# A change to a kernel

A Trainium2 kernel in raw Bass. Each change is traced through the code before it is run; then its result is given, and at the end why.

## The inputs

From the reference program:

~~~python
kernel_name = 'mk_seq_preln_d2_jaxref_r4_711fb6'
~~~

The reference program's inputs, by name, type and shape:

~~~text
L0_attn_x: float32 [4, 1024, 256]
L0_attn_W_attn: float32 [256, 768]
L0_attn_b_attn: float32 [768]
L0_attn_W_proj: float32 [256, 256]
L0_attn_b_proj: float32 [256]
L0_ffn_wqkv: float32 [2, 256, 1536]
L0_ffn_q_scale: float32 [2, 64]
L0_ffn_k_scale: float32 [2, 64]
L0_ffn_wo: float32 [2, 512, 256]
L0_ffn_ln_g: float32 [2, 256]
L0_ffn_ln_b: float32 [2, 256]
L0_ffn_w1: float32 [2, 256, 1364]
L0_ffn_b1: float32 [2, 1364]
L0_ffn_w2: float32 [2, 682, 256]
L0_ffn_b2: float32 [2, 256]
L1_attn_W_in: float32 [256, 1024]
L1_attn_conv_w: float32 [4, 512]
L1_attn_conv_b: float32 [512]
L1_attn_W_x: float32 [512, 48]
L1_attn_W_dt: float32 [16, 512]
L1_attn_b_dt: float32 [512]
L1_attn_A_log: float32 [512, 16]
L1_attn_D: float32 [512]
L1_attn_W_out: float32 [512, 256]
L1_ffn_w_router: float32 [256, 32]
L1_ffn_w_gate: float32 [32, 256, 256]
L1_ffn_w_up: float32 [32, 256, 256]
L1_ffn_w_down: float32 [32, 256, 256]
~~~

## The kernel

This version passes the check below. Parts that the changes do not touch are left out, as marked.

~~~python
from contextlib import ExitStack
from itertools import accumulate
import numpy as np
import concourse.bass as bass
from concourse import mybir
from concourse.alu_op_type import AluOpType as ALU
ACT = mybir.ActivationFunctionType
AX = mybir.AxisListType
F32 = mybir.dt.float32
BF16 = mybir.dt.bfloat16
I32 = mybir.dt.int32
U32 = mybir.dt.uint32
P = 128
SEQS, SEQ, DIM = 4, 1024, 256
TOKENS = SEQS * SEQ
TILES = TOKENS // P
CHUNK = 512
# ... lines 18 to 25 left out
NEG = -1e30
class Count:
    def __init__(self, sem, n, unroll=2, ahead=2):
        self.sem, self.n, self.unroll, self.ahead = sem, n, unroll, ahead
# ... lines 30 to 35 left out
class Transfers:
# ... lines 37 to 39 left out
        for sem in self.sems:
            eng.sem_inc(sem, self.n)
    def done(self, i, u, k=None):
        return self.sems[u], i * self.n + (self.n + (self.n if k is None else 16 * k))
    def before(self, i, u):
        return self.sems[u], i * self.n + self.n
class Pool_:
# ... lines 47 to 52 left out
    def sb(self, name, shape, dt=F32):
        return self.ctx.enter_context(self.nc.sbuf_tensor(f"{self.tag}_{name}", shape, dt))
    def ps(self, name, shape, dt=F32):
        return self.ctx.enter_context(self.nc.psum_tensor(f"{self.tag}_{name}", shape, dt))
    def sem(self, name):
        self.sems.append(self.nc.alloc_semaphore(f"{self.tag}_{name}"))
        return self.sems[-1]
    def transfers(self, name, n=1):
        return Transfers(self.sem(name + "_even"), self.sem(name + "_odd"), n)
    def count(self, name, n, unroll=2, ahead=2):
        return Count(self.sem(name), n, unroll, ahead)
# ... lines 64 to 94 left out
        self.sp, self.passed = sp, passed
    def wait_ge(self, sem, value):
        self.sp.wait_ge(sem, value)
        self.sp.sem_inc(self.passed, 1)
# ... lines 99 to 128 left out
def phase_qkv(nc, T):
    with ExitStack() as ctx:
# ... lines 131 to 133 left out
        ident = a.sb("ident", [P, P])
# ... lines 135 to 160 left out
        turned = a.sem("turned")
# ... lines 162 to 172 left out
        def reached(eng, sem, value):
            if value > 0:
                eng.wait_ge(sem, value)
# ... lines 176 to 296 left out
        def _(pe):
            def turn(c):
                pe.wait_ge(xn_ready, c + 1)
                reached(pe, xT_ready, c)
                for k in range(KD):
                    for t in range(CT):
                        last = nc.tensor.transpose(pT[:, k, t * P:(t + 1) * P], xn[:, c % 2, t, k * P:(k + 1) * P],
                                                   ident[:, :])
                last.then_inc(turned, 1)
# ... lines 306 to 352 left out
def phase_attention(nc, T):
    with ExitStack() as ctx:
# ... lines 355 to 359 left out
        NM, NE = len(max_units), len(exp_units)
# ... lines 361 to 374 left out
        turned = {g: n for n, (kind, g, half) in enumerate(stream) if kind == "turn" and half == 1}
        ident = a.sb("ident", [P, P])
# ... lines 377 to 398 left out
        fixed = a.sem("fixed")
# ... lines 400 to 408 left out
        weighted = a.sem("weighted")
# ... lines 410 to 416 left out
        def reached(eng, sem, value):
            if value > 0:
                eng.wait_ge(sem, value)
# ... lines 420 to 422 left out
        def beside(g, e):
            before = max_target(g, e - 1) if e else (max_target(g - 1, NE - 1) if g else NM)
# ... lines 425 to 502 left out
        def _(dve):
# ... lines 504 to 534 left out
            def take(f):
                dve.wait_ge(weighted, steps_done(f))
# ... lines 537 to 561 left out
        def _(act):
            for n, (kind, g, at) in enumerate(stream):
                act.wait_ge(scored_T, n + 1)
                if kind == "turn":
                    if g >= 2:
                        act.wait_ge(q_shifted, 64 * (g - 1))
                    nc.scalar.copy(shift_rows[:, g % 2, at, :], p_exp[:, n % SCORES, :]).then_inc(exped, 1)
# ... lines 569 to 579 left out
        def _(pe):
            pe.wait_ge(cast, 1)
            pe.wait_ge(fixed, 32)
# ... lines 583 to 597 left out
            def turn(n, g, half):
                pe.wait_ge(shift_ready, g + 1)
                reached(pe, exped, n - SCORES + 1)
                for t in range(4):
                    last = nc.tensor.matmul(p_exp[:, n % SCORES, t * P:(t + 1) * P], shift[:, g % 2, 4 * half + t, :],
                                            ident_b[:, :], start=True, stop=True)
                last.then_inc(scored_T, 1)
# ... lines 605 to 618 left out
            def weigh(g, step):
                Q, kb, _ = exp_units[GH * step]
                u = g % SETS
                skip = width(Q, kb)
                if step == 0:
                    pe.wait_ge(v_ready, g + 1)
                if kb == 0:
                    reached(pe, taken, 2 * g + Q - 1)
                pe.wait_ge(exped, place[g, GH * step + GH - 1] + 1)
                for h in range(GH):
                    x = NE * g + GH * step + h
                    last = nc.tensor.matmul(p_acc[32 * h:32 * h + 32, Q, skip:512], v[:, u, kb, h, :],
                                            probs[:, x % PROBS, skip:512], start=kb == 0, stop=kb == 4 * Q + 3,
                                            tile_position=(0, 32 * h))
                last.then_inc(weighted, 1)
# ... lines 634 to 646 left out
def phase_project(nc, T):
    with ExitStack() as ctx:
# ... lines 649 to 657 left out
        fixed = a.sem("fixed")
# ... lines 659 to 669 left out
        def _(sp):
# ... lines 671 to 673 left out
            sp.dma_start(w[:, :, :], T["w_proj"].rearrange("(k p) n -> p k n", p=P)).then_inc(fixed, 16)
            for t in range(CT):
                sp.dma_start(bias[:, t, :], T["b_proj"].rearrange("(a n) -> a n", a=1).broadcast_to([P, DIM])
                             ).then_inc(fixed, 16)
# ... lines 678 to 696 left out
            for u in range(2):
                sp.wait_ge(*x1_stored.done(pairs - 1, u))
                sp.wait_ge(*z_stored.done(pairs - 1, u))
            sp.wait_ge(first_row, 16)
        @block.gpsimd
        def _(pool):
            gate = Gate(pool, a.sem("pool_passed"))
            biased.prime(pool)
            pool.wait_ge(fixed, 16 * 5)
            with pool.Fori(0, pairs) as i:
                for u in range(2):
                    gate.wait_ge(*loaded.done(i, u))
# ... lines 709 to 711 left out
        def _(dve):
# ... lines 713 to 715 left out
            with dve.Fori(0, pairs) as i:
                for u in range(2):
                    dve.wait_ge(biased.sem, biased.of(i, u, 1))
                    dve.wait_ge(product.sem, product.of(i, u, 1))
                    dve.wait_ge(*x1_stored.before(i, u))
# ... lines 721 to 725 left out
                    dve.wait_ge(*z_stored.before(i, u))
# ... lines 727 to 737 left out
        def _(pe):
            product.prime(pe)
            pe.wait_ge(fixed, 16 * 5)
            with pe.Fori(0, pairs) as i:
                for u in range(2):
                    pe.wait_ge(*loaded.done(i, u))
# ... lines 744 to 749 left out
LH, LD, WIN = 8, 64, 128
INNER = LH * LD
HALF_D = LD // 2
def rope_tables():
# ... lines 754 to 758 left out
    scale = base[None] ** ((t[:, None] - SEQ // 2) / (WIN // 2))
# ... lines 760 to 763 left out
    before = np.where(np.arange(P)[None] < np.arange(P)[:, None], NEG, 0.0)
# ... lines 765 to 770 left out
def phase_window(nc, T, layer):
    with ExitStack() as ctx:
# ... lines 773 to 775 left out
        ident = a.sb("ident", [P, P])
# ... lines 777 to 785 left out
        before = a.sb("before", [P, 4, P])
# ... lines 787 to 812 left out
        p_y = scores[:, 0:2, :, :].rearrange("p a b c -> p (a b c)")
# ... lines 814 to 849 left out
        weighted = a.sem("weighted")
# ... lines 851 to 857 left out
        def reached(eng, sem, value):
            if value > 0:
                eng.wait_ge(sem, value)
# ... lines 861 to 865 left out
        def _(sp):
            def load(i):
# ... lines 868 to 871 left out
                if starts(i) and i:
                    sp.dma_start(before[1:P, u, :], T["z"][tok + 1:tok + P, P:DIM]).then_inc(loaded[u], 16)
                    sp.dma_start(before[0:1, u, :], T["zeros"][0:1, 0:P]).then_inc(loaded[u], 16)
                else:
                    sp.dma_start(before[:, u, :], T["z"][tok:tok + P, P:DIM]).then_inc(loaded[u], 16)
            sp.dma_start(ident[:, :], T["ident"][:, :]).then_inc(ident_loaded, 16)
# ... lines 878 to 894 left out
        def _(pool):
# ... lines 896 to 913 left out
            def rotated(i):
# ... lines 915 to 921 left out
                nc.gpsimd.tensor_tensor(qr[:, :, :], qka[:, 0, :, :], qkb[:, 0, :, :], ALU.add).then_inc(q_rotated, 1)
# ... lines 923 to 925 left out
                nc.gpsimd.tensor_scalar(rq[:, u, :], rnorm[:, u, 0, :], 1e12, 8.0, ALU.min, ALU.mult).then_inc(rq_ready, 1)
# ... lines 927 to 929 left out
        def _(dve):
            def norms(i):
                dve.wait_ge(squared, i + 1)
                nc.vector.tensor_reduce(norm2[:, i % 2, :], square[:, :, :], AX.X, ALU.add).then_inc(norm_ready, 1)
            def rotate(i, between=None):
# ... lines 935 to 947 left out
                nc.vector.tensor_tensor(qkb[:, :, :, hi], qk[:, :, :, lo], table(1, hi), ALU.mult).then_inc(qab_ready, 1)
# ... lines 949 to 951 left out
            def scale(i):
# ... lines 953 to 955 left out
                nc.vector.tensor_tensor(kr[:, :, :], ksum[:, :, :],
                                        rnorm[:, i % 2, 1, :].rearrange("p (h a) -> p h a", a=1)
                                        .broadcast_to([P, LH, LD]), ALU.mult).then_inc(k_rotated, 1)
# ... lines 959 to 971 left out
            def turned(i):
# ... lines 973 to 979 left out
            def divide(i):
                dve.wait_ge(weighted, i + 1)
# ... lines 982 to 985 left out
            def residual(i):
                dve.wait_ge(projected, i + 1)
                reached(dve, stored[i % 2], 16 * (i // 2))
                nc.vector.tensor_tensor(z1[:, i % 2, :], p_z, base[:, i % 4, :], ALU.add).then_inc(z1_ready, 1)
# ... lines 990 to 1006 left out
        def _(act):
            act.dma_start(wqkv[:, :, :], T["wqkv"][layer].rearrange("(k p) n -> p k n", p=P)).then_inc(wqkv_loaded, 16)
            for n, name in enumerate(("q_scale", "k_scale")):
                row = T[name][layer:layer + 1, :]
                act.dma_start(factor[:, 2 * n, :], row.broadcast_to([P, LD])).then_inc(rope_loaded, 16)
                for side in range(2):
                    here, other = side * HALF_D, (1 - side) * HALF_D
                    act.dma_start(factor[:, 2 * n + 1, here:here + HALF_D],
                                  row[:, other:other + HALF_D].broadcast_to([P, HALF_D])).then_inc(rope_loaded, 16)
            def put_hT(i):
                act.wait_ge(h_turned, i + 1)
                reached(act, v_done, i - 1)
                nc.scalar.copy(hT[:, i % 2, :, :].rearrange("p k n -> p (k n)"), p_h).then_inc(hT_ready, 1)
# ... lines 1020 to 1024 left out
            def put_v(i):
                act.wait_ge(v_done, i + 1)
                reached(act, weighted, i)
                nc.scalar.copy(v[:, i % 2, :], p_v[:, :]).then_inc(v_ready, 1)
# ... lines 1029 to 1048 left out
            def widen(i):
                act.wait_ge(inv_ready, i + 1)
                reached(act, inv_spread, i)
                nc.scalar.copy(inv_wide[:, :, :], inv[:, :].rearrange("p (h a) -> p h a", a=1)
                               .broadcast_to([P, LH, LD])).then_inc(wide_ready, 1)
            def put_invT(i):
                act.wait_ge(inv_spread, i + 1)
                reached(act, yT_ready, i)
                nc.scalar.copy(invT[:, :, :].rearrange("p t q -> p (t q)"), p_inv).then_inc(invT_ready, 1)
# ... lines 1058 to 1076 left out
        def _(pe):
            def turn_h(i):
# ... lines 1079 to 1082 left out
                nc.tensor.transpose(p_h[:, P:2 * P], before[:, i % 4, :], ident[:, :]).then_inc(h_turned, 1)
# ... lines 1084 to 1105 left out
            def score(i):
                pe.wait_ge(qkT_ready, i + 1)
                reached(pe, yT_ready, i)
                kind = 2 if starts(i) else i % 2
# ... lines 1110 to 1127 left out
            def weigh(i, half):
                if half == 0:
                    pe.wait_ge(pT_first, i + 1)
                    pe.wait_ge(v_ready, i + 1)
                else:
                    pe.wait_ge(pT_second, i + 1)
                for t in range(2 * half, 2 * half + 2):
                    for s in range(2):
                        for e in range(2):
                            n = 2 * t + e
                            last = nc.tensor.matmul(p_y[LD * e:LD * e + LD, t * P:(t + 1) * P],
                                                    v[:, s, n * LD:(n + 1) * LD], pT[:, place[n], s, :],
                                                    start=s == 0, stop=s == 1, tile_position=(0, LD * e))
                if half == 1:
                    last.then_inc(weighted, 1)
# ... lines 1143 to 1183 left out
def phase_feed_forward(nc, T, layer, last_layer):
    with ExitStack() as ctx:
        a = Pool_(nc, ctx, f"E{layer}")
        src, dst = T["z1"], T["x2"] if last_layer else T["z"]
# ... lines 1188 to 1190 left out
        ident = a.sb("ident", [P, P])
# ... lines 1192 to 1211 left out
        p_T = a.ps("p_T", [P, KD, CHUNK])
# ... lines 1213 to 1230 left out
        turned = a.sem("turned")
# ... lines 1232 to 1235 left out
        summed = a.sem("summed")
# ... lines 1237 to 1240 left out
        def reached(eng, sem, value):
            if value > 0:
                eng.wait_ge(sem, value)
# ... lines 1244 to 1249 left out
        def _(sp):
            col = lambda ap: ap.rearrange("(m p) -> p m", p=P)
            one = lambda ap: ap.rearrange("(p m) -> p m", m=1)
            tiles = lambda ap: ap.rearrange("(t p) d -> p t d", p=P)
            def load(i):
                u, tok = i % 2, i * CHUNK
                reached(sp, hn_ready, i - 1)
                sp.dma_start(h[:, u, :, 0:P], tiles(src[tok + 1:tok + 1 + CHUNK, 0:P])).then_inc(loaded[u], 16)
                if starts(i):
                    sp.dma_start(h[0:1, u, 0, P:DIM], T["zeros"][0:1, 0:P]).then_inc(loaded[u], 16)
                    sp.dma_start(h[1:P, u, 0, P:DIM], src[tok + 1:tok + P, P:DIM]).then_inc(loaded[u], 16)
                    sp.dma_start(h[:, u, 1:CT, P:DIM], tiles(src[tok + P:tok + CHUNK, P:DIM])).then_inc(loaded[u], 16)
                else:
                    sp.dma_start(h[:, u, :, P:DIM], tiles(src[tok:tok + CHUNK, P:DIM])).then_inc(loaded[u], 16)
            def load_rest(i):
                u, tok = i % 2, i * CHUNK
                reached(sp, z2_ready, i - 1)
                sp.dma_start(rest[:, u, :, :], tiles(src[tok + 1:tok + 1 + CHUNK, :])).then_inc(rest_loaded[u], 16)
                if last_layer:
                    sp.dma_start(x1[:, u, :, :], tiles(T["x1"][tok:tok + CHUNK, :])).then_inc(rest_loaded[u], 16)
            load(0)
            sp.dma_start(ident[:, :], T["ident"][:, :]).then_inc(ident_loaded, 16)
# ... lines 1272 to 1287 left out
            for t in range(CT):
                sp.dma_start(b2[:, t, :], T["b2"][layer:layer + 1, :].broadcast_to([P, DIM])).then_inc(b2_loaded, 16)
# ... lines 1290 to 1323 left out
        def _(dve):
# ... lines 1325 to 1342 left out
            def gate(i, m):
                cols = slice(0, CHUNK if m < FM - 1 else HALF)
                dve.wait_ge(gelu, FM * i + m + 1)
                nc.vector.scalar_tensor_tensor(act_out[:, i % 2, m, cols], p_ag[:, m % 2, 0, cols], b1[:, 0, m:m + 1],
                                               gated[:, m % 2, cols], ALU.add, ALU.mult).then_inc(act_ready, 1)
            def residual(i):
# ... lines 1349 to 1351 left out
                dve.wait_ge(summed, i + 1)
                nc.vector.tensor_tensor(z2[:, u, :, :], p_out[:, :, :], rest[:, u, :, :], ALU.add).then_inc(z2_ready, 1)
# ... lines 1354 to 1366 left out
        def _(act):
            def put_hT(i):
                act.wait_ge(turned, i + 1)
                reached(act, product, FM * (i - 1))
                for k in range(KD):
                    nc.scalar.activation(hT[:, i % 2, k, :], p_T[:, k, :], ACT.Identity, bias=shift[:, k:k + 1],
                                         scale=gain[:, k:k + 1]).then_inc(hT_ready, 1)
# ... lines 1374 to 1393 left out
        def _(pe):
            def turn(i):
                pe.wait_ge(hn_ready, i + 1)
                reached(pe, hT_ready, KD * i)
                for k in range(KD):
                    for t in range(CT):
                        last = nc.tensor.transpose(p_T[:, k, t * P:(t + 1) * P], hn[:, i % 2, t, k * P:(k + 1) * P],
                                                   ident[:, :])
                last.then_inc(turned, 1)
# ... lines 1403 to 1422 left out
            def reduce(i):
# ... lines 1424 to 1437 left out
                last.then_inc(summed, 1)
# ... lines 1439 to 1449 left out
XT = DI // P
NS, RANK = 16, DIM // 16
TAPS = 4
def phase_front(nc, T):
    with ExitStack() as ctx:
# ... lines 1455 to 1461 left out
        ident = a.sb("ident", [P, P])
# ... lines 1463 to 1480 left out
        xs = a.sb("xs", [P, 3, XT, CHUNK])
# ... lines 1482 to 1491 left out
        p_T = a.ps("p_T", [P, CHUNK])
# ... lines 1493 to 1505 left out
        turned = a.sem("turned")
# ... lines 1507 to 1527 left out
        def reached(eng, sem, value):
            if value > 0:
                eng.wait_ge(sem, value)
        def place(k):
            per = SEQ // CHUNK
# ... lines 1533 to 1544 left out
        def _(sp):
            rows = lambda ap: ap.rearrange("(m p) -> p m", p=P)
            tiles = lambda ap: ap.rearrange("(m p) n -> p m n", p=P)
# ... lines 1548 to 1555 left out
            sp.dma_start(ident[:, :], T["ident"][:, :]).then_inc(ident_loaded, 16)
# ... lines 1557 to 1563 left out
            sp.dma_start(w_x[:, :, :], tiles(T["w_x"])).then_inc(small_loaded, 16)
            for m in range(XT):
                sp.dma_start(w_dt[32 * m:32 * m + RANK, :], T["w_dt"][:, m * P:(m + 1) * P]).then_inc(small_loaded, 16)
            for k in range(K + 2):
# ... lines 1568 to 1576 left out
                if k < K:
# ... lines 1578 to 1580 left out
                    sp.dma_start(region("xs", k), xs[:, k % 3, :, :]).then_inc(xs_stored[k % 3], 16)
# ... lines 1582 to 1586 left out
            for u in range(2):
                for done in (z_stored, ndt_stored, ndu_stored):
                    sp.wait_ge(done[u], 16 * K // 2)
# ... lines 1590 to 1633 left out
        def _(dve):
# ... lines 1635 to 1644 left out
            def normalise(k):
                u = k % 2
                dve.wait_ge(rstd_ready, k + 1)
                reached(dve, turned, KD * k)
                for t in range(CT):
                    last = nc.vector.tensor_scalar(xn[:, t, :], x[:, u, t, :], mean_var[:, u, t, 0:1],
                                                   rstd[:, u, t:t + 1], ALU.subtract, ALU.mult)
# ... lines 1652 to 1657 left out
            def convolve(k):
# ... lines 1659 to 1661 left out
                for n, m in enumerate(ON_DVE):
                    nc.vector.tensor_scalar(conv[:, n, :], xin[:, b, m, at:at + CHUNK], conv_w[:, m, 0:1], None, ALU.mult)
                for j in range(1, TAPS):
                    dve.drain()
                    for n, m in enumerate(ON_DVE):
                        last = nc.vector.scalar_tensor_tensor(conv[:, n, :], xin[:, b, m, at + j:at + j + CHUNK],
                                                              conv_w[:, m, j:j + 1], conv[:, n, :], ALU.mult, ALU.add)
                last.then_inc(conv_ready, 1)
            def logs_first(k):
                dve.wait_ge(series_ready, k + 1)
                nc.vector.tensor_tensor(poly[:, :, :], poly[:, :, :], ex[:, :, :], ALU.mult)
                dve.drain()
                nc.vector.scalar_tensor_tensor(poly[:, :, :], poly[:, :, :], -0.5, ex[:, :, :], ALU.add, ALU.mult)
            def logs_second(k):
                dve.drain()
                nc.vector.scalar_tensor_tensor(poly[:, :, :], poly[:, :, :], 1.0, ex[:, :, :], ALU.add, ALU.mult)
# ... lines 1678 to 1704 left out
        def _(act):
            def put_xT(k):
                for c in range(KD):
                    act.wait_ge(turned, KD * k + c + 1)
                    reached(act, made, USES * (k - 2) + 2 * XT)
                    nc.scalar.copy(xT[:, k % 2, c, :], p_T[:, :]).then_inc(xT_ready, 1)
            def put_low(k):
# ... lines 1712 to 1714 left out
                nc.scalar.copy(low[:, k % 2, :], p_low[:, :]).then_inc(low_ready, 1)
# ... lines 1716 to 1721 left out
            def put_lin(k, pair):
# ... lines 1723 to 1725 left out
                for n in range(2):
                    m = 2 * pair + n
                    nc.scalar.activation(lin[:, k % 2, m, :], p_dt[:, n, :], ACT.Identity, bias=dt_b[:, m:m + 1], scale=-1.0
                                         ).then_inc(lin_ready, 1)
            def put_xs(k):
                reached(act, xs_stored[k % 3], 16 * (k // 3))
                reached(act, ndu_ready, k - 2)
                for n, m in enumerate(ON_PE):
                    use = USES * k + 2 * XT + n
                    act.wait_ge(made, use + 1)
                    nc.scalar.activation(xs[:, k % 3, m, :], p_o[:, use % BANKS, :], ACT.Silu, bias=conv_b[:, m:m + 1]
                                         ).then_inc(xs_ready, 1)
                act.wait_ge(conv_ready, k + 1)
                for n, m in enumerate(ON_DVE):
                    nc.scalar.activation(xs[:, k % 3, m, :], conv[:, n, :], ACT.Silu, bias=conv_b[:, m:m + 1]
                                         ).then_inc(xs_ready, 1)
            def logs(k):
# ... lines 1743 to 1746 left out
                nc.scalar.activation(ex[:, :, :], lg[:, :, :], ACT.Exp, scale=-1.0).then_inc(ex_ready, 1)
# ... lines 1748 to 1774 left out
        def _(pe):
            def turn(k):
                pe.wait_ge(xn_ready, k + 1)
                for c in range(KD):
                    reached(pe, xT_ready, KD * k + c)
                    for t in range(CT):
                        last = nc.tensor.transpose(p_T[:, t * P:(t + 1) * P], xn[:, t, c * P:(c + 1) * P], ident[:, :])
                    last.then_inc(turned, 1)
# ... lines 1783 to 1790 left out
            def convolve(k):
                _, b, at = place(k)
                for i, m in enumerate(ON_PE):
# ... lines 1794 to 1800 left out
            def lower(k):
                reached(pe, low_ready, k)
                for m in range(XT):
                    pe.wait_ge(xs_ready, XT * k + m + 1)
                    last = nc.tensor.matmul(p_low[:, :], w_low[:, m, :], xs[:, k % 3, m, :],
# ... lines 1806 to 1817 left out
            turn(0)
            pe.wait_ge(w_loaded, 16 * KD)
            for k in range(K + 1):
                if k < K:
                    for j in range(XT):
                        project(k, j)
                if k == 1:
                    pe.wait_ge(small_loaded, 16 * (TAPS + 3 + XT))
                if k >= 1:
                    lower(k - 1)
                if k < K:
                    project(k, XT)
                    project(k, XT + 1)
                if k >= 1:
                    raise_dt(k - 1, 0)
                if k < K:
                    project(k, XT + 2)
                    project(k, XT + 3)
                if k >= 1:
                    raise_dt(k - 1, 1)
                if k < K:
                    if k == 0:
                        pe.wait_ge(built, 1)
                    convolve(k)
                if k + 1 < K:
                    turn(k + 1)
SMALL = 1.0 / 64
def phase_scan(nc, T):
    with ExitStack() as ctx:
        a = Pool_(nc, ctx, "H")
# ... lines 1848 to 1856 stand in the diff
        rate = a.sb("rate", [P, XT, NS])
        skip = a.sb("skip", [P, XT])
        skip_diag = a.sb("skip_diag", [P, XT, P])
        ndt = a.sb("ndt", [P, 2, SEQ])
        ndu = a.sb("ndu", [P, 2, SEQ])
# ... lines 1862 to 1874 stand in the diff
        dt_loaded = [a.sem(f"dt_loaded_{b}") for b in range(2)]
        tail_loaded = [a.sem(f"tail_loaded_{b}") for b in range(2)]
        row_loaded = [a.sem(f"row_loaded_{s}") for s in range(NS)]
        decayed = a.sem("decayed")
        fed = a.sem("fed")
# ... lines 1880 to 1892 stand in the diff
            sp.dma_start(rate[:, :, :], T["a_log"].rearrange("(m p) s -> p m s", p=P)).then_inc(fixed, 16)
            sp.dma_start(skip[:, :], T["d"].rearrange("(m p) -> p m", p=P)).then_inc(fixed, 16)
            def rows(g):
                i, m = tiles[g]
                return slice(i * DI + m * P, i * DI + (m + 1) * P)
            def load_dt(g):
                reached(sp, scanned, NS * (g - 1))
                for dst, name in ((ndt, "ndt"), (ndu, "ndu")):
                    sp.dma_start(dst[:, g % 2, :], T[name][rows(g), :]).then_inc(dt_loaded[g % 2], 16)
            def load_tail(g):
                reached(sp, stored[g % 2], 16 * (g // 2))
                for dst, name in ((xs, "xs"), (sz, "sz")):
                    sp.dma_start(dst[:, g % 2, :], T[name][rows(g), :]).then_inc(tail_loaded[g % 2], 16)
            def load_row(i, s):
# ... lines 1907 to 1923 stand in the diff
            for g in range(len(tiles)):
                i, m = tiles[g]
                if g + 1 < len(tiles):
                    load_dt(g + 1)
                if g:
# ... lines 1929 to 1934 stand in the diff
            store(len(tiles) - 1)
            for b in range(2):
# ... lines 1937 to 1942 stand in the diff
            for n, (g, s) in enumerate(units):
# ... lines 1944 to 1952 stand in the diff
            for m in range(XT):
                nc.gpsimd.tensor_scalar(skip_diag[:, m, :], ident[:, :], skip[:, m:m + 1], None, ALU.mult)
            nc.gpsimd.tensor_scalar(minus[:, :], ident[:, :], -1.0, None, ALU.mult).then_inc(diag_ready, 1)
            def feeds(n):
                g, s = units[n]
                i, m = tiles[g]
# ... lines 1959 to 1982 stand in the diff
            def times_c(n):
                g, s = units[n]
# ... lines 1985 to 2046 stand in the diff
def phase_moe(nc, T):
    with ExitStack() as ctx:
        a = Pool_(nc, ctx, "I")
        K, XB, RING, XE, YR, YB = CHUNKS, 4, 10, 8, 4, 8
        REST = CAPACITY - P
        N = CT * EXPERTS
        ident = a.sb("ident", [P, P])
        upto = a.sb("upto", [P, P])
        ones = a.sb("ones", [P, P])
        spare = a.sb("spare", [P, TILES])
        w = a.sb("w", [P, XT, DIM])
        w_r = a.sb("w_r", [P, KD, EXPERTS])
        number = a.sb("number", [P, CT, EXPERTS])
        power = a.sb("power", [P, CT])
        stats = a.sb("stats", [P, CT, 6])
        mean_var = a.sb("mean_var", [P, 2, CT, 2])
        spread = a.sb("spread", [P, CT])
        rstd = a.sb("rstd", [P, 2, CT])
        ygT = a.sb("ygT", [P, 2, XT, CHUNK])
        x = a.sb("x", [P, 2, CT, DIM])
        x3 = a.sb("x3", [P, 2, CT, DIM])
        xt = a.sb("xt", [P, XB, CT, DIM])
        base = a.sb("base", [P, TILES, DIM])
        xT = a.sb("xT", [P, 2, KD, CHUNK])
        top = a.sb("top", [P, CT])
# ... lines 2072 to 2098 left out
        bank = a.ps("bank", [P, 8, 512])
        p_out = bank[:, 0:4, :].rearrange("p (u t) (s d) -> p u (t s) d", u=2, s=2)
        p_T = bank[:, 4:6, :]
# ... lines 2102 to 2106 left out
        p_y = bank[:, 6:8, :].rearrange("p u (s d) -> p u s d", s=2)
        fixed = a.sem("fixed")
# ... lines 2109 to 2121 left out
        turned = a.sem("turned")
# ... lines 2123 to 2144 left out
        def reached(eng, sem, value):
            if value > 0:
                eng.wait_ge(sem, value)
        @block.sync
        def _(sp):
            tiles = lambda ap: ap.rearrange("(t p) d -> p t d", p=P)
            halves = lambda ap: ap.rearrange("(k p) n -> p k n", p=P)
            def load(c):
                u, per = c % 2, SEQ // CHUNK
                row, at = c // per * DI, c % per * CHUNK
# ... lines 2155 to 2157 left out
                sp.dma_start(x[:, u, :, :], tiles(T["x2"][c * CHUNK:(c + 1) * CHUNK, :])).then_inc(x_loaded[u], 16)
            def load_weights(e):
                r = e % RING
                reached(sp, down, e - RING + 1)
                for dst, name in ((wg, "w_gate"), (wu, "w_up"), (wd, "w_down")):
                    sp.dma_start(dst[:, r, :, :], halves(T[name][e * DIM:(e + 1) * DIM, :])).then_inc(w_loaded[r], 16)
# ... lines 2164 to 2169 left out
            sp.dma_start(ident[:, :], T["ident"][:, :]).then_inc(fixed, 16)
            load(1)
            for t in range(CT):
                sp.dma_start(number[:, t, :], T["numbers"][:, :]).then_inc(fixed, 16)
            sp.dma_start(upto[:, :], T["upto"][:, :]).then_inc(fixed, 16)
            sp.dma_start(spare[:, :], T["spare"][:, :]).then_inc(fixed, 16)
# ... lines 2176 to 2189 left out
        def _(pool):
# ... lines 2191 to 2193 left out
            def inverse(c):
                pool.wait_ge(var_ready, c + 1)
                nc.gpsimd.tensor_scalar(spread[:, :], mean_var[:, c % 2, :, 1], EPS, None, ALU.add)
# ... lines 2197 to 2204 left out
            def sums(c):
                pool.wait_ge(xt_ready, c + 1)
                nc.gpsimd.tensor_tensor(base[:, c * CT:(c + 1) * CT, :], x3[:, c % 2, :, :], xt[:, c % XB, :, :], ALU.add
# ... lines 2208 to 2222 left out
        def _(dve):
            wide = lambda ap: ap.rearrange("p (t e) -> p t e", e=1).broadcast_to([P, CT, EXPERTS])
            def residual(c):
# ... lines 2226 to 2229 left out
                nc.vector.tensor_tensor(x3[:, u, :, :], p_out[:, u, :, :], x[:, u, :, :], ALU.add).then_inc(x3_ready, 1)
# ... lines 2231 to 2239 left out
            def normalise(c):
# ... lines 2241 to 2243 left out
                for t in range(CT):
                    last = nc.vector.tensor_scalar(xt[:, c % XB, t, :], x3[:, c % 2, t, :], mean_var[:, c % 2, t, 0:1],
                                                   rstd[:, c % 2, t:t + 1], ALU.subtract, ALU.mult)
# ... lines 2247 to 2304 left out
            def put_y(e):
# ... lines 2306 to 2309 left out
                nc.vector.tensor_copy(y[0:REST, b, 1, :], p_y[0:REST, u, 1, :]).then_inc(y_ready, 1)
            def combine(t):
                dve.wait_ge(fetched[t % YB], 16 * (t // YB + 1))
                nc.vector.scalar_tensor_tensor(base[:, t, :], fetched_y[:, t % YB, :], weight[:, t:t + 1], base[:, t, :],
                                               ALU.mult, ALU.add).then_inc(out_ready, 1)
            nc.vector.memset(carry[:, 0, :], 0.0)
            for c in range(K + 2):
# ... lines 2317 to 2319 left out
                if c == 1:
                    dve.wait_ge(fixed, 16 * (3 + CT))
# ... lines 2322 to 2340 left out
        def _(act):
# ... lines 2342 to 2349 left out
            def put_xT(c):
                act.wait_ge(turned, c + 1)
                reached(act, routed, c - 1)
                nc.scalar.copy(xT[:, c % 2, :, :], p_T).then_inc(xT_ready, 1)
# ... lines 2354 to 2376 left out
        def _(pe):
# ... lines 2378 to 2386 left out
            def turn(c):
                pe.wait_ge(xt_ready, c + 1)
                reached(pe, xT_ready, c)
                for k in range(KD):
                    for t in range(CT):
                        last = nc.tensor.transpose(p_T[:, k, t * P:(t + 1) * P], xt[:, c % XB, t, k * P:(k + 1) * P],
                                                   ident[:, :])
                last.then_inc(turned, 1)
# ... lines 2395 to 2402 left out
            def ranks(c):
# ... lines 2404 to 2410 left out
                nc.tensor.matmul(p_rank, ones[:, :], carry[:, u, :].rearrange("p (t e) -> p t e", t=1)
                                 .broadcast_to([P, CT, EXPERTS]), start=False, stop=True).then_inc(ranked, 1)
# ... lines 2413 to 2445 left out
            for c in range(K + 2):
                if c < K:
                    project(c)
                if c == 1:
                    pe.wait_ge(fixed, 16 * (3 + CT))
# ... lines 2451 to 2508 left out
    arrays, T = {}, {}
# ... lines 2510 to 2513 left out
        T[name] = nc.dram_tensor(f"in_{name}", a.shape, mybir.dt.from_np(a.dtype), kind="ExternalInput").ap()
    for name, shape in _BETWEEN.items():
        T[name] = nc.dram_tensor(f"between_{name}", shape, F32, kind="Internal").ap()
    for name in ("q_parts", "k_parts"):
        T[name] = nc.dram_tensor(f"between_{name}", (3 * SEQS * DIM, SEQ), BF16, kind="Internal").ap()
# ... lines 2519 to 2522 left out
~~~

## The check

Each version is built for the chip and then run in the instruction-level simulator with its race detector on. The run must end, and the outputs must be finite and agree with the reference within bounds. A version can fail by a data race, a semaphore race, a deadlock, NaN or inf, wrong values, a read of memory that it has not written, or a refusal by the build. The simulator fills memory that was never written with NaN and refuses most reads of bytes that still belong to an earlier tile. The race detector takes semaphore waits and drains, with what follows from them, as order. Queue order serves between TensorE's matmuls and transposes, except in the row-tile case below; on another engine it does not order a compute instruction's write after an earlier compute instruction's read, whatever the distance. It also counts as data races, when nothing orders them, two engines on one PSUM bank and 32-partition quadrant, reads included; two matmuls from different row tiles of one tiling mode into one bank and quadrant; and two Pool instructions in which different Q7 cores both read or both write the same 16 partitions, the cores being counted from each operand's start partition. A wait on an engine's compute instruction covers its earlier compute instructions. Most reads of SBUF or PSUM bytes last written under another tensor's name are refused, padding included.

## Change 1, to the kernel above

~~~diff
--- before.py
+++ after.py
@@ -1848,9 +1848,15 @@
         tiles = [(i, m) for i in range(SEQS) for m in range(XT)]
         units = [(g, s) for g in range(len(tiles)) for s in range(NS)]
         NU = len(units)
-        shared = [s % 3 == 1 for g, s in units]
-        shared_before = list(accumulate(shared, initial=0))
-        own_before = [n - k for n, k in enumerate(shared_before)]
+        CLASS = "TTDPTDTDPTDTPDTD"
+        NB = SEQ // P
+        HB = NB // 2
+        NEXT_C = CLASS.index("P", NS // 2)
+        kind = [CLASS[s] for g, s in units]
+        before = {c: list(accumulate((k == c for k in kind), initial=0)) for c in "TDP"}
+        per = {c: CLASS.count(c) for c in "TDP"}
+        weighted = [s for s in range(NS) if CLASS[s] != "T"]
+        row_bytes = [16 if CLASS[s] == "T" else 32 for s in range(NS)]
         AHEAD = 4
         ident = a.sb("ident", [P, P])
         minus = a.sb("minus", [P, P])
@@ -1862,13 +1868,17 @@
         xs = a.sb("xs", [P, 2, SEQ])
         sz = a.sb("sz", [P, 2, SEQ])
         bs = a.sb("bs", [P, NS, SEQ])
-        cs = a.sb("cs", [P, NS, SEQ])
+        cs = a.sb("cs", [P, len(weighted), SEQ])
+        c_rows = a.sb("c_rows", [NS, SEQ])
+        cT = a.sb("cT", [P, 2, NB, NS])
+        turning = a.sb("turning", [P, 3, SEQ])
+        sT = a.sb("sT", [P, 2, NB, P])
         feed = a.sb("feed", [P, AHEAD, SEQ])
         handed = a.sb("handed", [P, 2, SEQ])
         part = a.sb("part", [P, 3, SEQ])
         pool_part = a.sb("pool_part", [P, 2, SEQ])
         decay = a.ps("decay", [P, 2, SEQ])
-        state = a.ps("state", [P, SEQ])
+        p_T = a.ps("p_T", [P, 2, HB, P])
         p_y = a.ps("p_y", [P, 2, CHUNK])
         fixed = a.sem("fixed")
         diag_ready = a.sem("diag_ready")
@@ -1880,13 +1890,23 @@
         scanned = a.sem("scanned")
         parted = a.sem("parted")
         pool_parted = a.sem("pool_parted")
-        summed = a.sem("summed")
+        d_summed = a.sem("d_summed")
+        p_summed = a.sem("p_summed")
+        t_summed = a.sem("t_summed")
+        c_loaded = a.sem("c_loaded")
+        turned = a.sem("turned")
+        copied = a.sem("copied")
         yg_ready = a.sem("yg_ready")
         stored = [a.sem(f"stored_{b}") for b in range(2)]
         block = ctx.enter_context(nc.Block())
         def reached(eng, sem, value):
             if value > 0:
                 eng.wait_ge(sem, value)
+        def use_of(n):
+            i = units[n][0] // XT
+            return before["T"][n] + 1 + i + (n % (XT * NS) > (XT - 1) * NS + NEXT_C and i + 1 < SEQS)
+        def use_of_c(i):
+            return before["T"][(XT * i - 1) * NS + NEXT_C] + i if i else 0
         @block.sync
         def _(sp):
             sp.dma_start(ident[:, :], T["ident"][:, :]).then_inc(fixed, 16)
@@ -1907,17 +1927,24 @@
                 if i:
                     done = NS * (XT * i - 1) + s + 1
                     sp.wait_ge(scanned, done)
-                    sp.wait_ge(parted, own_before[done])
-                    sp.wait_ge(pool_parted, shared_before[done])
-                for dst, at in ((bs, s), (cs, NS + s)):
-                    sp.dma_start(dst[:, s, :], T["bc"][i * 2 * NS + at:i * 2 * NS + at + 1, :]
+                    sp.wait_ge(parted, before["D"][done])
+                    sp.wait_ge(pool_parted, before["P"][done])
+                sp.dma_start(bs[:, s, :], T["bc"][i * 2 * NS + s:i * 2 * NS + s + 1, :]
+                             .broadcast_to([P, SEQ])).then_inc(row_loaded[s], 16)
+                if s in weighted:
+                    sp.dma_start(cs[:, weighted.index(s), :], T["bc"][i * 2 * NS + NS + s:i * 2 * NS + NS + s + 1, :]
                                  .broadcast_to([P, SEQ])).then_inc(row_loaded[s], 16)
+            def load_c(i):
+                if i:
+                    sp.wait_ge(turned, 2 * use_of_c(i - 1) + 2)
+                sp.dma_start(c_rows[:, :], T["bc"][i * 2 * NS + NS:(i + 1) * 2 * NS, :]).then_inc(c_loaded, 16)
             def store(g):
                 sp.wait_ge(yg_ready, g + 1)
                 sp.dma_start(T["ygT"][rows(g), :], sz[:, g % 2, :]).then_inc(stored[g % 2], 16)
             load_dt(0)
             load_row(0, 0)
             load_row(0, 1)
+            load_c(0)
             load_tail(0)
             for s in range(2, NS):
                 load_row(0, s)
@@ -1929,6 +1956,8 @@
                     store(g - 1)
                 if g + 1 < len(tiles):
                     load_tail(g + 1)
+                if m == 0 and i + 1 < SEQS:
+                    load_c(i + 1)
                 if m == XT - 1 and i + 1 < SEQS:
                     for s in range(NS):
                         load_row(i + 1, s)
@@ -1937,6 +1966,22 @@
                 sp.wait_ge(stored[b], 16 * len(tiles) // 2)
         @block.scalar
         def _(act):
+            def put_c(i):
+                for h in range(2):
+                    act.wait_ge(turned, 2 * use_of_c(i) + h + 1)
+                    nc.scalar.copy(cT[:, i % 2, h * HB:(h + 1) * HB, :], p_T[:, h, :, 0:NS]).then_inc(copied, 1)
+            def weigh(n):
+                g, s = units[n]
+                i, k = g // XT, before["T"][n]
+                act.wait_ge(copied, 2 * use_of_c(i) + 2)
+                if k >= 2:
+                    act.wait_ge(t_summed, k - 1)
+                for h in range(2):
+                    act.wait_ge(turned, 2 * use_of(n) + h + 1)
+                    for b in range(HB):
+                        last = nc.scalar.activation(sT[:, k % 2, h * HB + b, :], p_T[:, h, b, :], ACT.Copy,
+                                                    scale=cT[:, i % 2, h * HB + b, s:s + 1])
+                    last.then_inc(copied, 1)
             act.wait_ge(fixed, 48)
             nc.scalar.activation(rate[:, :, :], rate[:, :, :], ACT.Exp)
             act.drain()
@@ -1944,9 +1989,20 @@
                 m = tiles[g][1]
                 if s == 0:
                     act.wait_ge(dt_loaded[g % 2], 32 * (g // 2 + 1))
-                reached(act, scanned, n - 1)
+                if n >= 2 and kind[n - 2] == "D":
+                    act.wait_ge(parted, before["D"][n - 1])
+                else:
+                    reached(act, scanned, n - 1)
                 nc.scalar.activation(decay[:, n % 2, :], ndt[:, g % 2, :], ACT.Exp, scale=rate[:, m, s:s + 1]
                                      ).then_inc(decayed, 1)
+                if n == 1:
+                    put_c(0)
+                if n >= 2:
+                    i = units[n - 2][0] // XT + 1
+                    if units[n - 2] == (XT * i - 1, NEXT_C) and i < SEQS:
+                        put_c(i)
+                    if kind[n - 2] == "T":
+                        weigh(n - 2)
         @block.gpsimd
         def _(pool):
             pool.wait_ge(fixed, 48)
@@ -1959,24 +2015,23 @@
                 if s == 0:
                     pool.wait_ge(dt_loaded[g % 2], 32 * (g // 2 + 1))
                 if m == 0:
-                    pool.wait_ge(row_loaded[s], 32 * (i + 1))
+                    pool.wait_ge(row_loaded[s], row_bytes[s] * (i + 1))
                 reached(pool, scanned, n - AHEAD + 1)
                 nc.gpsimd.tensor_tensor(feed[:, n % AHEAD, :], ndu[:, g % 2, :], bs[:, s, :], ALU.mult
                                         ).then_inc(fed, 1)
             def shared_product(n):
                 g, s = units[n]
-                k = shared_before[n]
+                k = before["P"][n]
                 if tiles[g][1] == 0:
                     pool.wait_ge(row_loaded[s], 32 * (tiles[g][0] + 1))
                 pool.wait_ge(scanned, n + 1)
-                if k >= 2:
-                    pool.wait_ge(summed, [j for j in range(n) if shared[j]][k - 2] + 1)
-                nc.gpsimd.tensor_tensor(pool_part[:, k % 2, :], handed[:, k % 2, :], cs[:, s, :], ALU.mult
+                reached(pool, p_summed, k - 1)
+                nc.gpsimd.tensor_tensor(pool_part[:, k % 2, :], handed[:, k % 2, :], cs[:, weighted.index(s), :], ALU.mult
                                         ).then_inc(pool_parted, 1)
             for n in range(NU + 2):
                 if n < NU:
                     feeds(n)
-                if n >= 2 and shared[n - 2]:
+                if n >= 2 and kind[n - 2] == "P":
                     shared_product(n - 2)
         @block.vector
         def _(dve):
@@ -1985,62 +2040,106 @@
                 i, m = tiles[g]
                 if m == 0:
                     dve.wait_ge(row_loaded[s], 32 * (i + 1))
-                k = own_before[n]
+                k = before["D"][n]
+                reached(dve, d_summed, k - 2)
                 dve.wait_ge(scanned, n + 1)
-                if k >= 3:
-                    dve.wait_ge(summed, [j for j in range(n) if not shared[j]][k - 3] + 1)
-                nc.vector.tensor_tensor(part[:, k % 3, :], state[:, :], cs[:, s, :], ALU.mult).then_inc(parted, 1)
+                nc.vector.tensor_tensor(part[:, k % 3, :], decay[:, n % 2, :], cs[:, weighted.index(s), :], ALU.mult
+                                        ).then_inc(parted, 1)
             def tail(g):
                 dve.wait_ge(tail_loaded[g % 2], 32 * (g // 2 + 1))
-                dve.wait_ge(summed, NS * (g + 1))
+                dve.wait_ge(d_summed, per["D"] * (g + 1))
+                dve.wait_ge(p_summed, per["P"] * (g + 1))
+                dve.wait_ge(t_summed, per["T"] * (g + 1))
                 nc.vector.tensor_tensor(sz[:, g % 2, :], p_y[:, :, :].rearrange("p a b -> p (a b)"),
                                         sz[:, g % 2, :], ALU.mult).then_inc(yg_ready, 1)
-            waiting = None
             for n, (g, s) in enumerate(units):
-                k = shared_before[n]
-                if not shared[n]:
-                    if waiting is not None:
-                        times_c(waiting)
-                    waiting = n
+                k = before[kind[n]][n]
                 dve.wait_ge(decayed, n + 1)
                 dve.wait_ge(fed, n + 1)
-                if shared[n]:
+                if kind[n] == "P":
                     reached(dve, pool_parted, k - 1)
                     out = handed[:, k % 2, :]
+                elif kind[n] == "T":
+                    if k >= 3:
+                        dve.wait_ge(turned, 2 * use_of([j for j in range(n) if kind[j] == "T"][k - 3]) + 2)
+                    out = turning[:, k % 3, :]
                 else:
-                    reached(dve, parted, own_before[n])
-                    out = state[:, :]
+                    out = decay[:, n % 2, :]
                 nc.vector.tensor_tensor_scan(out, decay[:, n % 2, :], feed[:, n % AHEAD, :], 0.0,
                                              ALU.mult, ALU.add).then_inc(scanned, 1)
-                if shared[n] and waiting is not None:
-                    times_c(waiting)
-                    waiting = None
-                if g and s == 2:
+                if kind[n] == "D":
+                    times_c(n)
+                if g and s == 1:
                     tail(g - 1)
-            if waiting is not None:
-                times_c(waiting)
             tail(len(tiles) - 1)
         @block.tensor
         def _(pe):
-            pe.wait_ge(fixed, 48)
-            pe.wait_ge(diag_ready, 1)
-            for n, (g, s) in enumerate(units):
-                if s == 0:
-                    reached(pe, yg_ready, g)
-                    pe.wait_ge(tail_loaded[g % 2], 32 * (g // 2 + 1))
-                    for c in range(2):
-                        nc.tensor.matmul(p_y[:, c, :], skip_diag[:, tiles[g][1], :],
-                                         xs[:, g % 2, c * CHUNK:(c + 1) * CHUNK], start=True, stop=False)
-                if shared[n]:
-                    pe.wait_ge(pool_parted, shared_before[n] + 1)
-                    src = pool_part[:, shared_before[n] % 2, :]
-                else:
-                    pe.wait_ge(parted, own_before[n] + 1)
-                    src = part[:, own_before[n] % 3, :]
+            started = set()
+            def skip_term(g):
+                if g in started:
+                    return
+                started.add(g)
+                reached(pe, yg_ready, g)
+                pe.wait_ge(tail_loaded[g % 2], 32 * (g // 2 + 1))
+                for c in range(2):
+                    nc.tensor.matmul(p_y[:, c, :], skip_diag[:, tiles[g][1], :],
+                                     xs[:, g % 2, c * CHUNK:(c + 1) * CHUNK], start=True, stop=False)
+            def turn_c(i):
+                u = use_of_c(i)
+                pe.wait_ge(c_loaded, 16 * (i + 1))
+                for h in range(2):
+                    if u:
+                        pe.wait_ge(copied, 2 * u + h - 1)
+                    for b in range(HB):
+                        at = (h * HB + b) * P
+                        last = nc.tensor.transpose(p_T[:, h, b, 0:NS], c_rows[:, at:at + P], ident[0:NS, 0:NS])
+                    last.then_inc(turned, 1)
+            def turn(n):
+                u, k = use_of(n), before["T"][n]
+                pe.wait_ge(scanned, n + 1)
+                for h in range(2):
+                    pe.wait_ge(copied, 2 * u + h - 1)
+                    for b in range(HB):
+                        at = (h * HB + b) * P
+                        last = nc.tensor.transpose(p_T[:, h, b, :], turning[:, k % 3, at:at + P], ident[:, :])
+                    last.then_inc(turned, 1)
+            def bring(n):
+                g, s = units[n]
+                skip_term(g)
+                k = before["T"][n]
+                for h in range(2):
+                    pe.wait_ge(copied, 2 * use_of(n) + h + 1)
+                    for b in range(HB):
+                        last = nc.tensor.matmul(p_y[:, h, b * P:(b + 1) * P], sT[:, k % 2, h * HB + b, :], minus[:, :],
+                                                start=False, stop=False)
+                last.then_inc(t_summed, 1)
+            def add(n, src, done):
+                g, s = units[n]
+                skip_term(g)
                 for c in range(2):
                     last = nc.tensor.matmul(p_y[:, c, :], minus[:, :], src[:, c * CHUNK:(c + 1) * CHUNK],
                                             start=False, stop=s == NS - 1)
-                last.then_inc(summed, 1)
+                last.then_inc(done, 1)
+            pe.wait_ge(fixed, 48)
+            pe.wait_ge(diag_ready, 1)
+            turn_c(0)
+            for n in range(NU + 5):
+                if 0 <= n - 4 < NU and kind[n - 4] == "P":
+                    k = before["P"][n - 4]
+                    pe.wait_ge(pool_parted, k + 1)
+                    add(n - 4, pool_part[:, k % 2, :], p_summed)
+                if 0 <= n - 2 < NU and kind[n - 2] == "T":
+                    bring(n - 2)
+                if 0 <= n - 1 < NU and kind[n - 1] == "D":
+                    k = before["D"][n - 1]
+                    pe.wait_ge(parted, k + 1)
+                    add(n - 1, part[:, k % 3, :], d_summed)
+                if n < NU:
+                    i = units[n][0] // XT + 1
+                    if units[n] == (XT * i - 1, NEXT_C) and i < SEQS:
+                        turn_c(i)
+                    if kind[n] == "T":
+                        turn(n)
 EXPERTS = 32
 CAPACITY = int(-(-1.25 * TOKENS // EXPERTS))
 SLOTS = EXPERTS * CAPACITY
~~~

### Trace

1. Hunks in order.
 - Setup: `shared*` is replaced by `CLASS`, `kind`, `before`, `per`, `weighted`, `row_bytes` and `NEXT_C`.
 - Buffers: `cs` shrinks to `len(weighted)` rows. `c_rows`, `cT`, `turning`, `sT` and PSUM `p_T` are new; PSUM `state` goes.
 - Semaphores: `summed` splits into `d_summed`, `p_summed`, `t_summed`; `c_loaded`, `turned`, `copied` are new; `use_of` and `use_of_c` number the uses of `p_T`.
 - SP: `load_row` loads C rows only for weighted s, and `load_c` fills `c_rows`.
 - ACT: `put_c` and `weigh` are added, with a new wait before the Exp of unit n where unit n-2 is D.
 - Pool: `row_bytes`, `p_summed` and the index into `cs` change.
 - DVE: D scans in place into `decay`, T into `turning`; `tail` moves to s == 1.
 - PE: rewritten with `skip_term`, `turn_c`, `turn`, `bring`, `add`, over `range(NU + 5)`.

2. Classes. "TTDPTDTDPTDTPDTD" has T at 0, 1, 4, 6, 9, 11, 14 (7), D at 2, 5, 7, 10, 13, 15 (6), and P at 3, 8, 12 (3). That makes 16. `NEXT_C` = 8, a P unit. `weighted` has 9 entries.

3. Space. PSUM: `decay` 8 KiB, `p_T` 2·4·128·4 = 4 KiB, `p_y` 4 KiB, so 16 KiB and 8 banks, which fits exactly. SBUF: `cs` gives back 28 KiB; the new buffers take 4 + 1 + 12 + 8 = 25 KiB. There is no growth.

4. Does the Exp for unit n overwrite `decay[:, n % 2]` too early? If unit n-2 is D, ACT waits `parted` at `before["D"][n - 1]`, which counts unit n-2, so both the scan and `times_c` are over. Otherwise it waits `scanned` n-1, the scan of n-2. The two halves lie in separate banks. Closed.

5. D path on DVE. The scan reads `decay` (PSUM) and `feed` (SBUF), one PSUM tensor input, and writes the same addresses it reads. `times_c` waits `scanned` n+1 before reading. `part[:, k % 3]` needs unit k-3 summed: `reached(dve, d_summed, k - 2)`. Closed.

6. T and P buffers. `turning[:, k % 3]` waits for both `turned` halves of T unit k-3. `handed` waits `pool_parted` k-1, and `pool_part` waits `p_summed` k-1; both release use k-2. `sT[:, k % 2]` waits `t_summed` k-1. All counts agree.

7. Numbering of `p_T`. Use 0 is `turn_c(0)`, and unit 0 has use 0+1+0 = 1. For sequence i ≥ 1 the C turn comes at s = 8 of the previous sequence's last tile: T units before it plus i. T units at s > 8 there get one more through the comparison in `use_of`. PE reaches `turn_c` at unit n, and ACT does `put_c` at iteration n+2, before any `weigh` of a later T, so the orders agree. `turn` waits `copied` 2u+h-1, which is half h of use u-1. Each half is one bank (4·128·4 = 2 KiB), so PE does not write a bank while ACT reads it. Closed.

8. DMA. `load_c(i)` waits `turned` for use of C i-1 before overwriting `c_rows`; PE reads it after `c_loaded` 16(i+1). `load_row` waits `scanned`, `parted` and `pool_parted` through the same unit. Pool's first-tile wait is 16 per sequence for T rows and 32 for others, matching one or two DMAs. Nothing reads a `cs` row of a T class. Closed.

9. Accumulation in `p_y`. `skip_term` opens each bank with start=True. At PE iteration 16 of a tile, P unit 12 goes first, then T unit 14, then D unit 15 with stop. The next tile's `skip_term` comes first through `bring` at its iteration 2, after `yg_ready`. The Trainium skill's PSUM page has start=False matmuls add where the bits are set, and `bring`'s four 128-column pieces cover the bank. Closed.

10. A tile boundary in the middle. DVE runs `tail(g - 1)` after the scan of (g, 1). It needs T unit 14 of g-1: `weigh` for it runs on ACT at iteration (g, 0), after that Exp, and `bring` on PE at (g, 0). PE's wait in `skip_term(g)` arises only at (g, 2). There is no cycle here.

11. ACT operands. `ACT.Copy` takes a [P, 1] `scale` from `cT`; the ScalarE pages allow a per-partition scale pointer. Whether the builder treats Copy specially is not printed. `cT` is waited on through `copied` 2·use_of_c(i)+2.

12. Last trips. Does every T unit get weighed? ACT's loop header is original line 1943, `for n, (g, s) in enumerate(units):`, which no hunk changes, so n ends at NU-1. The only call is `if kind[n - 2] == "T": weigh(n - 2)`. The last trip handles unit NU-3, s = 13, a D. Unit NU-2 has s = 14, which is T. Unit NU-1 is a D. `weigh(NU - 2)` would need n = NU, and the hunk goes straight from the loop to `@block.gpsimd`, so no call follows.

13. Who needs that copy? PE runs to `NU + 5`; at n = NU it calls `bring(NU - 2)`, which waits `copied` at 2u+1 for h = 0. Here before["T"] = 28·XT - 1 and i = 3, so u = 28·XT + 3. The increments made are two for each of 4 `put_c` and two for each of 28·XT - 1 `weigh` calls: 2·(28·XT + 3) = 2u. The wait for 2u+1 is never met.

14. Could another instruction raise `copied`? Its only increments are in `put_c` and `weigh`. `put_c(i)` needs i < SEQS and is used up. PE therefore stops. D unit NU-1 is never added, `t_summed` stays one short of per["T"]·len(tiles), the final `tail` on DVE waits for ever, and SP's `store(len(tiles) - 1)` waits on `yg_ready`.

15. Weighing. The races examined close on counted waits, and mid-run progress holds. The fault is certain on every schedule: ACT lags its weighing by two units but its loop has no two extra trips, unlike Pool's `range(NU + 2)` and PE's `range(NU + 5)`. The remaining doubt is a builder rule on Copy with a scale pointer, which would strike earlier but has no support. The forecast is a hang at the end of the scan phase.

Verdict before the run: it deadlocks (chance of passing: 3 in 100).

### Result

The version deadlocked.

~~~text
DeadlockException: Deadlock detected!
simulate(): machine quiescent with 40 timeline(s) still parked — deadlock:
  The program has branches, so an instruction said to be still to come may never run.
  Core 0: PE is stuck at I-33945 (Matmult, kernel.py:2113): H_copied (Sem132) is 230 and must be >= 231. Everything found on this core that adds to it h
~~~

## Trying a fix

Steps 12 to 14 found this fault: with XT = 4, u is 115, so `copied` (`H_copied`) stands at 2u = 230 while PE's `bring(NU - 2)` needs 231. The message is cut after that. A repair must supply ACT's missing `weigh(NU - 2)` after its loop.

~~~diff
--- before.py
+++ after.py
@@ -2004,4 +2004,7 @@
                     if kind[n - 2] == "T":
                         weigh(n - 2)
+            for n in range(NU - 2, NU):
+                if kind[n] == "T":
+                    weigh(n)
         @block.gpsimd
         def _(pool):
~~~

The added call raises `copied` to 232, so both halves of the last `bring` pass, then the last D unit is added and `tail` and the final store run. Its own waits are met: `t_summed` needs k - 1 = 110 earlier brings, and `turned` both halves from `turn(NU - 2)`. No buffer grows. What remains is a fault hidden by the stop, such as wrong values or a race reported only at the end. Chance of passing: 88 in 100.

The patched version passed the check.

The run confirms the missing call as the fault and shows nothing hidden behind it in the simulator; the patched version was not run on a chip. The patch cures: the last T unit is now scaled into `sT` before PE reads it. It adds no order beyond that call's own waits and gives up no overlap and no part of the change. The printed loops show no second place to mend, since Pool and PE already run past NU.

## Why change 1 failed

The rule comes from the code: a wait needs a value that the issued increments can reach. Before the change ACT had no delayed work to flush. DVE's and Pool's delayed products were flushed, by the closing `if waiting is not None: times_c(waiting)` and by `range(NU + 2)`. A chip would hang likewise, by the Trainium skill's page on hangs, which names unsatisfiable semaphore waits; not run there.

The trace in hindsight. The forecast of a hang at the end of the scan phase was right. Steps 12 and 13 decided it, and step 14 rightly excluded any other source of the increment. The doubt left in steps 11 and 15, `ACT.Copy` with a scale pointer, is settled for the build and the simulator by the patched version, which uses the same call; for the chip that pass settles nothing. The trace named no second fault, and the passing run showed none.

To carry over. When a software-pipelined engine handles unit n - 2 inside a loop over n, count the calls left after the last trip against the waits of the consumer. Here Pool's and PE's loops had extra trips and ACT's had none.
